# A change to a kernel

A Trainium2 kernel in raw Bass. Each change is traced through the code before it is run; then its result is given, and at the end why.

## The inputs

The reference program's inputs, by name, type and shape:

~~~text
x: float32 [16, 128, 256]
cond_2048: float32 [16, 256]
L0_cond_Wq: float32 [128, 128]
L0_cond_Wo: float32 [128, 128]
L1_cond_ada_w: float32 [256, 1536]
L1_cond_ada_b: float32 [1536]
L1_cond_qkv_w: float32 [256, 6144]
L1_cond_qkv_b: float32 [6144]
L1_cond_out_w: float32 [2048, 256]
L1_cond_out_b: float32 [256]
L1_cond_ffn_w1: float32 [256, 1024]
L1_cond_ffn_b1: float32 [1024]
L1_cond_ffn_w2: float32 [1024, 256]
L1_cond_ffn_b2: float32 [256]
~~~

## The kernel

This version passes the check below. Parts that the changes do not touch are left out, as marked.

~~~python
from contextlib import ExitStack
import concourse.bass as bass
from concourse import mybir
ALU = mybir.AluOpType
ACT = mybir.ActivationFunctionType
F32 = mybir.dt.float32
F32R = mybir.dt.float32r
I32 = mybir.dt.int32
AX_X = mybir.AxisListType.X
P = 128
B, T, DIM = 16, 128, 256
NH, DK = 8, 16
UNITS = B // 2 * 4
NEG = -1e30
H, DH = 16, 128
KT = DIM // P
# ... lines 17 to 20 left out
NG = B // GB
GT = GB * T
HP = 32
ROWS_ONE = 48
BIASES = 12 + KT + MC + KT + 3 * H
EPS = 1e-6
QKV_COLS = KT * 3 * INNER
CHUNK = 1024
# ... lines 29 to 33 left out
def wait(eng, sem, value):
    if not isinstance(value, int) or value > 0:
        eng.wait_ge(sem, value)
def build(nc, x, cond, Wq, Wo, ada_w, ada_b, qkv_w, qkv_b, out_w, out_b, ffn_w1, ffn_b1, ffn_w2, ffn_b2, consts, out):
    top = ExitStack()
    def sem(name):
        return top.enter_context(nc.semaphore(name))
    def sb(ctx, name, shape, dt=F32):
        return ctx.enter_context(nc.sbuf_tensor(name, shape, dt))
    with top:
        X = sb(top, "X", [P, B, DIM])
        w_hi = sb(top, "w_hi", [P, QKV_COLS], F32R)
        w_lo = sb(top, "w_lo", [P, QKV_COLS], F32R)
        cst = sb(top, "cst", [P, C_ID + P])
        ada = sb(top, "ada", [P, 12, B])
        gb1 = sb(top, "gb1", [P, KT, B])
        gb2 = sb(top, "gb2", [P, KT, B])
# ... lines 51 to 56 left out
        psum.append(top.enter_context(nc.psum_tensor("pair", [P, 2, 512], F32)))
        ring = top.enter_context(nc.psum_tensor("ring", [P, 4, 512], F32))
        banks = psum[0:2] + [psum[2][:, i, :] for i in range(2)] + [ring[:, i, :] for i in range(4)]
        norm1 = Norm(sem, sb, top, "one")
        dve_n1, pe_n1 = sem("dve_n1"), sem("pe_n1")
        first_block(nc, sem, sb, x, cond, Wq, Wo, ada_w, ada_b, qkv_w, qkv_b, out_b, ffn_b1, ffn_b2,
                    consts, X, w_hi, w_lo, cst, ada, gb1, gb2, bias, qkvb, qb_s, adab, ob, b2, ident, psum, ring,
                    norm1, dve_n1, pe_n1)
        kept = nc.dram_tensor("kept", (B, T, DIM), F32).ap()
        saved, act_x2, dve_x2, pe_f1 = (sem(n) for n in ("saved", "act_x2", "dve_x2", "pe_f1"))
        norm2 = Norm(sem, sb, top, "two")
        x2f = sb(top, "x2f", [P, KT, B * T])
        wo_hi = sb(top, "wo_hi", [P, H * DIM], F32R)
        wo_lo = sb(top, "wo_lo", [P, H * DIM], F32R)
        attention(nc, sem, sb, kept, saved, norm1, dve_n1, pe_n1, norm2, X, w_hi, w_lo, wo_hi, wo_lo, ada, gb1, qkvb,
                  qb_s, ident, banks, out_w, ffn_w1, ffn_w2, x2f, act_x2, dve_x2, pe_f1)
        ffn(nc, sem, sb, kept, norm2, x2f, act_x2, dve_x2, pe_f1, X, w_hi, w_lo, wo_hi, wo_lo, ada, gb2, b1, ident,
            banks, out)
class Norm:
    def __init__(self, sem, sb, ctx, tag):
# ... lines 77 to 84 left out
        self.act_sums, self.act_squares = sem(f"act_sums_{tag}"), sem(f"act_squares_{tag}")
        self.linked = sem(f"linked_{tag}")
def transposed(nc, ident, xn, half, bank):
    for k in range(KT):
# ... lines 89 to 92 left out
def row_sums(nc, norm, X, g, junk):
    for b in range(GB):
        last = nc.scalar.activation(junk(b), X[:, bass.ds(g * GB + b, 1), :].rearrange("p o d -> p (o d)"), ACT.Identity,
                                    accum_out=norm.sums[:, b:b + 1])
    last.then_inc(norm.act_sums, 1)
def row_means(dve, norm, g):
    wait(dve, norm.act_sums, g + 1)
    dve.tensor_scalar(norm.mean[:, :], norm.sums[:, :], -1.0 / DIM, None, ALU.mult).then_inc(norm.linked, 1)
def row_squares(nc, act, norm, X, g, junk):
    wait(act, norm.linked, g * LINKS + 1)
    nc.scalar.copy(norm.taken[:, :], norm.mean[:, 0:1])
    for b in range(GB):
        last = nc.scalar.activation(junk(b), X[:, bass.ds(g * GB + b, 1), :].rearrange("p o d -> p (o d)"), ACT.Square,
                                    bias=norm.mean[:, b:b + 1], accum_out=norm.squares[:, b:b + 1])
    last.then_inc(norm.act_squares, 1)
def deviations(dve, norm, g):
    wait(dve, norm.act_squares, g + 1)
    dve.tensor_scalar(norm.var[:, :], norm.squares[:, :], 1.0 / DIM, EPS, ALU.mult, ALU.add).then_inc(norm.linked, 1)
    wait(dve, norm.linked, g * LINKS + 2)
    dve.tensor_scalar(norm.half[:, :], norm.var[:, :], -0.5, None, ALU.mult)
    dve.tensor_scalar(norm.rst[:, :].bitcast(I32), norm.var[:, :].bitcast(I32), -0.5, 1597463007.0,
                      ALU.mult, ALU.add).then_inc(norm.linked, 1)
    wait(dve, norm.linked, g * LINKS + 3)
    for i in range(3):
        dve.tensor_tensor(norm.work[:, :], norm.rst[:, :], norm.rst[:, :], ALU.mult).then_inc(norm.linked, 1)
        wait(dve, norm.linked, g * LINKS + 4 + 3 * i)
        dve.tensor_tensor(norm.work[:, :], norm.work[:, :], norm.half[:, :], ALU.mult).then_inc(norm.linked, 1)
        wait(dve, norm.linked, g * LINKS + 5 + 3 * i)
        dve.scalar_tensor_tensor(norm.rst[:, :], norm.work[:, :], 1.5, norm.rst[:, :], ALU.add,
                                 ALU.mult).then_inc(norm.linked, 1)
        wait(dve, norm.linked, g * LINKS + 6 + 3 * i)
def normal_rows(dve, norm, xn, X, g):
    for b in range(GB):
        last = dve.tensor_scalar(xn(b), X[:, bass.ds(g * GB + b, 1), :].rearrange("p o d -> p (o d)"),
                                 norm.mean[:, b:b + 1], norm.rst[:, b:b + 1], ALU.add, ALU.mult)
    return last
def first_block(nc, sem, sb, x, cond, Wq, Wo, ada_w, ada_b, qkv_w, qkv_b, out_b, ffn_b1, ffn_b2,
                consts, X, w_hi, w_lo, cst, ada, gb1, gb2, bias, qkvb, qb_s, adab, ob, b2, ident, psum, ring,
                norm1, dve_n1, pe_n1):
# ... lines 132 to 137 stand in the diff
        wT = sb(ctx, "wT", [P, 2, P])
        wq_h = sb(ctx, "wq_h", [P, P], F32R)
        wq_l = sb(ctx, "wq_l", [P, P], F32R)
        identr = sb(ctx, "identr", [P, P], F32R)
        cndT = sb(ctx, "cndT", [P, KT, B])
        mb = sb(ctx, "mb", [P, 2, 512])
        rows = sb(ctx, "rows", [B, 2, DIM])
        xm = sb(ctx, "xm", [P, 512])
        xh = sb(ctx, "xh", [P, 512], F32R)
        xl = sb(ctx, "xl", [P, 512], F32R)
        qh = sb(ctx, "qh", [P, 512], F32R)
        ql = sb(ctx, "ql", [P, 512], F32R)
        QS = sb(ctx, "QS", [P, 2, 4, 512], F32R)
        KS = sb(ctx, "KS", [P, 2, 4, 512], F32R)
        mx = sb(ctx, "mx", [P, 4, 2], F32R)
        pt = sb(ctx, "pt", [P, 2, 2, 2, 512])
        V = sb(ctx, "V", [P, 2, 4, NH, HP])
        late = sb(ctx, "late", [P, 2048])
        rin = sb(ctx, "rin", [P, 2, 2 * NH])
        stage = sb(ctx, "stage", [P, 2, CHUNK])
        oT = late[:, 0:1024].rearrange("p (b n) -> p b n", b=2)
        ctxs = late[:, 1024:1536].rearrange("p (i n) -> p i n", i=4)
        ctxT = late[:, 1536:2048]
        first = pt[:, 0, :, :, :].rearrange("p a s n -> p (a s n)")
        wqo = first[:, 0:2 * P].rearrange("p (i n) -> p i n", i=2)
# ... lines 163 to 174 stand in the diff
        act_set, dve_set, set_done, pool_set, pe_wT, pe_ada, ada_done = (sem(n) for n in (
            "act_set", "dve_set", "set_done", "pool_set", "pe_wT", "pe_ada", "ada_done"))
        pool_m, pool_x, pe_q, act_q1, dve_ql, pe_v, act_v = (sem(n) for n in (
            "pool_m", "pool_x", "pe_q1", "act_q1", "dve_ql", "pe_v", "act_v"))
        pe_s, dve_max, pe_sh, act_exp, pe_pv = (sem(n) for n in ("pe_s", "dve_max", "pe_sh", "act_exp", "pe_pv"))
        act_o, pe_oT, dve_rin, dve_ctx, pe_ctxT, act_ctxT, pe_out, dve_x, act_hi, pool_lo = (sem(n) for n in (
# ... lines 181 to 186 stand in the diff
            g, r = divmod(n - lag, 4)
            return g if r == 0 and 0 <= g < NGR else None
# ... lines 189 to 198 stand in the diff
                        sp.wait_ge(l_q[g % 2], LQ * (g // 2))
                    sp.wait_ge(act_q1, g + 1)
                    for c in (0, 2):
# ... lines 202 to 208 stand in the diff
                        for s in range(2):
# ... lines 210 to 257 stand in the diff
                        if c < CHUNKS:
                            weights(c)
            @block.gpsimd
            def _(pool):
# ... lines 262 to 268 stand in the diff
                    wait(pool, pool_m, 2 * g + 1)
                    wait(pool, pe_q, g)
                    pool.tensor_copy(xh[:, :], xm[:, :]).then_inc(pool_m, 1)
# ... lines 272 to 291 stand in the diff
                def project(g):
                    wait(pe, pool_x, g + 1)
                    wait(pe, act_v, max(g - 1, min(g, 1)))
                    if g == 2:
                        pe.wait_ge(act_q1, 2)
                        pe.wait_ge(dve_ql, 2)
                    products(nc, vbank[:, :], lambda k: wq_h[:, :], lambda k: wq_l[:, :], lambda k: xh[:, :],
                             lambda k: xl[:, :], True, True, range(1)).then_inc(pe_q, 1)
                def values(g):
                    taken = min(g + 2, NGR) if g else 1
                    wait(pe, act_q1, taken)
                    wait(pe, dve_ql, taken)
                    for bk in range(4):
                        last = nc.tensor.matmul(vbank[:, bk * P:(bk + 1) * P],
                                                X[:, 2 * g + bk // 2, bk % 2 * P:(bk % 2 + 1) * P], wT[:, 0, :],
                                                start=True, stop=True)
                    last.then_inc(pe_v, 1)
                def modulations(part):
                    for m in range(3 * part, 3 * part + 3):
                        for k in range(KT):
                            last = nc.tensor.matmul(tbank[:, m * B:(m + 1) * B], aw[k][:, m * P:(m + 1) * P],
                                                    cndT[:, k, :], start=(k == 0), stop=(k == KT - 1))
                    last.then_inc(pe_ada, 1)
# ... lines 315 to 321 stand in the diff
                            r = slice(64 * s, 64 * s + ROWS_ONE + 1)
                            k0 = b * 256 + kt * P
                            last = nc.tensor.matmul(ring[:, 2 * b + s, kt * 256:kt * 256 + 256],
                                                    KS[r, g % 2, j, k0:k0 + P], QS[r, g % 2, j, b * 256:b * 256 + 256],
                                                    start=(kt == 0), stop=True, skip_group_check=True)
                            if kt == 1:
                                last.then_inc(pe_s, 1)
                def shift(n, b):
                    for s in range(2):
                        wait(pe, dve_max, 4 * n + 2 * b + s + 1)
                        for qt in range(2):
                            out = ring[:, 2 * b + s, :].rearrange("p (k q) -> p k q", k=2)[:, :, qt * P:(qt + 1) * P]
                            last = nc.tensor.matmul(out, mx[:, 2 * b + s, qt:qt + 1].to_broadcast([P, P]),
                                                    identr[:, None, :].to_broadcast([P, 2, P]),
                                                    start=False, stop=True, skip_group_check=True)
                        last.then_inc(pe_sh, 1)
                def pv(n, kt):
                    g, j = divmod(n, 4)
                    col = j % 2 * 256
                    for b in range(2):
                        for s in range(2):
                            row = (2 * s + b) * HP
                            last = nc.tensor.matmul(O[row:row + HP, j // 2, col:col + 256],
                                                    V[:, g % 2, b * 2 + kt, 2 * j + s, :],
                                                    pt[:, n % 2, b, s, kt * 256:kt * 256 + 256],
                                                    start=(kt == 0), stop=(kt == 1))
# ... lines 348 to 354 stand in the diff
                    last = nc.tensor.transpose(tbank[:, 256 + k * B:256 + (k + 1) * B], cnd[:, k * P:(k + 1) * P],
                                               ident[0:B, 0:B])
                last.then_inc(pe_wT, 1)
                pe.wait_ge(act_set, 1)
                pe.wait_ge(dve_set, 1)
                project(0)
                values(0)
                project(1)
# ... lines 363 to 375 stand in the diff
                        g = tail_of(n, 5 + t)
                        if g is not None:
                            wait(pe, act_o, 2 * g + t + 1)
                            if t == 0:
                                wait(pe, dve_x, g)
                                if g == 0:
                                    pe.wait_ge(ada_done, 1)
                            else:
                                wait(pe, dve_ctx, 2 * g + 1)
                            for qt in range(2):
                                for jj in range(2):
                                    last = nc.tensor.transpose(tbank[:, (2 * qt + jj) * P:(2 * qt + jj + 1) * P],
# ... lines 388 to 398 left out
                        nc.tensor.matmul(tbank[:, :], wT[:, 1, :], ctxT, start=True, stop=True).then_inc(pe_out, 1)
                    if n % 4 == 2 and n // 4 + 2 < NGR:
                        project(n // 4 + 2)
                    if n % 4 == 3 and n // 4 + 1 < NGR:
                        values(n // 4 + 1)
                    if 0 <= n - 1 < UNITS:
                        if (n - 1) % 4 == 0:
                            wait(pe, act_v, (n - 1) // 4 + 1)
                        if (n - 1) % 2 == 0:
                            wait(pe, act_o, (n - 1) // 2 - 1)
                        wait(pe, act_exp, 4 * n)
                        pv(n - 1, 0)
# ... lines 411 to 418 stand in the diff
                        pe.wait_ge(dve_n1, 1)
                        pe.wait_ge(act_exp, 4 * UNITS)
                        for half in range(2):
# ... lines 422 to 427 stand in the diff
                nc.scalar.copy(wq_h[:, :], tbank[:, 0:P]).then_inc(act_set, 1)
                def queries(g):
                    wait(act, pe_q, g + 1)
                    if g:
                        act.wait_ge(l_qd[(g - 1) % 2], LG * ((g - 1) // 2 + 1))
                    nc.scalar.copy(qh[:, :], vbank[:, :]).then_inc(act_q1, 1)
                def values(g):
                    wait(act, pe_v, g + 1)
                    if g == 0:
                        act.wait_ge(pool_set, 1)
                    nc.scalar.copy(V[:, g % 2, :, :, 0:DK],
                                   vbank[:, :].rearrange("p (k h d) -> p k h d", k=4, h=NH)).then_inc(act_v, 1)
                def exponentials(n, b):
# ... lines 441 to 444 left out
                    for s in range(2):
                        wait(act, pe_sh, 4 * n + 2 * b + s + 1)
                        nc.scalar.activation(pt[:, n % 2, b, s, :], ring[:, 2 * b + s, :], ACT.Exp,
                                             scale=DK ** -0.5).then_inc(act_exp, 1)
                def sums(g, half):
# ... lines 450 to 454 left out
                    nc.scalar.copy(oT[:, half, :], O[:, half, :]).then_inc(act_o, 1)
# ... lines 456 to 458 left out
                for n in range(LAST + 1):
                    if 0 <= n - 1 < UNITS:
                        exponentials(n - 1, 1)
                    if n % 4 == 2 and n // 4 + 2 < NGR:
                        queries(n // 4 + 2)
                    g = tail_of(n, 4)
                    if g is not None:
                        sums(g, 0)
                    g = tail_of(n, 5)
                    if g is not None:
                        sums(g, 1)
                    g = tail_of(n, 7)
                    if g is not None:
                        wait(act, pe_ctxT, g + 1)
# ... lines 473 to 482 stand in the diff
                        act.wait_ge(pool_x, NGR)
                        act.wait_ge(l_q[(NGR - 1) % 2], LQ * (NGR // 2))
                        act.wait_ge(dve_x, 2)
                        row_sums(nc, norm1, X, 0, normal)
                    if n == UNITS - 3:
                        row_squares(nc, act, norm1, X, 0, normal)
            @block.vector
            def _(dve):
                count = [0]
                def chain(ins):
                    count[0] += 1
# ... lines 494 to 500 left out
                        wait(dve, pe_s, 4 * n + 2 * b + s + 1)
                        dve.tensor_reduce(mx[:, 2 * b + s, :], ring[:, 2 * b + s, :].rearrange("p (k q) -> p k q", k=2),
                                          AX_X, ALU.max, negate=True).then_inc(dve_max, 1)
                def modulated():
                    dve.wait_ge(pe_ada, 4)
                    chain(dve.tensor_copy(bias[:, :], tbank[:, 12 * B:12 * B + BIASES]))
                    chain(dve.tensor_tensor(ada[:, :, :], tbank[:, 0:12 * B].rearrange("p (m b) -> p m b", m=12),
                                            adab[:, :, None].to_broadcast([P, 12, B]), ALU.add))
                    chain(dve.tensor_scalar(ada[:, 2:4, :], ada[:, 2:4, :], 1.0, None, ALU.add))
                    chain(dve.tensor_scalar(ada[:, 8:10, :], ada[:, 8:10, :], 1.0, None, ALU.add))
                    chain(dve.tensor_tensor(gb1[:, :, :], ada[:, 4:6, :], ob[:, :, None].to_broadcast([P, KT, B]),
                                            ALU.mult))
# ... lines 513 to 518 stand in the diff
                dve.tensor_copy(cndT[:, :, :], tbank[:, 256:256 + KT * B].rearrange("p (k n) -> p k n", k=KT))
                dve.tensor_copy(wT[:, :, :], tbank[:, 0:256].rearrange("p (i n) -> p i n", i=2)).then_inc(dve_set, 1)
                low(0)
                low(1)
                for n in range(LAST + 1):
                    if n < UNITS:
                        maxima(n, 0)
                    if n == 1:
                        modulated()
                    if n % 4 == 2 and n // 4 + 2 < NGR:
                        low(n // 4 + 2)
                    for t in range(2):
                        g = tail_of(n, 5 + t)
                        if g is not None:
                            wait(dve, pe_oT, 2 * g + t + 1)
                            ov = tbank[:, :].rearrange("p (h d) -> p h d", d=HP)
                            dve.reciprocal(rin[:, t, :], ov[:, :, DK]).then_inc(dve_rin, 1)
# ... lines 536 to 539 left out
                            for b in range(2):
                                last = dve.tensor_tensor(
                                    ctxs[:, 2 * b:2 * b + 2, 64 * t:64 * t + 64].rearrange("p q (y e) -> p q y e", y=4),
                                    ov_b[:, :, :, b, 0:DK], rin_b[:, :, :, b, None].to_broadcast([P, 2, 4, DK]),
                                    ALU.mult)
                            last.then_inc(dve_ctx, 1)
                    g = tail_of(n, 8)
                    if g is not None:
                        wait(dve, pe_out, g + 1)
                        xg = X[:, 2 * g:2 * g + 2, :]
                        dve.tensor_tensor(xg, tbank[:, :].rearrange("p (b d) -> p b d", b=2), xg,
                                          ALU.add).then_inc(dve_x, 1)
# ... lines 552 to 555 left out
                    if n == UNITS:
                        deviations(dve, norm1, 0)
                        normal_rows(dve, norm1, normal, X, 0).then_inc(dve_n1, 1)
def products(nc, bank, w_hi, w_lo, x_hi, x_lo, start, stop, ks):
    terms = [(w, x, k) for k in ks for w, x in ((w_hi, x_hi), (w_hi, x_lo), (w_lo, x_hi))]
# ... lines 561 to 563 left out
def split_input(w_hi, w_lo):
    return [w[:, X2_COL:X2_COL + KT * B * T].rearrange("p (k t) -> p k t", k=KT) for w in (w_hi, w_lo)]
def hidden(nc, bank, w_hi, w_lo, gn, cn):
    x2 = split_input(w_hi, w_lo)
    return products(nc, bank[:, :],
                    lambda k: w_hi[:, FFN_BLOCKS[k] + cn * P:FFN_BLOCKS[k] + (cn + 1) * P],
                    lambda k: w_lo[:, FFN_BLOCKS[k] + cn * P:FFN_BLOCKS[k] + (cn + 1) * P],
                    lambda k: x2[0][:, k, bass.ds(gn * GT, GT)],
                    lambda k: x2[1][:, k, bass.ds(gn * GT, GT)], True, True, range(KT))
def attention(nc, sem, sb, kept, saved, norm1, dve_n1, pe_n1, norm2, X, w_hi, w_lo, wo_hi, wo_lo, ada, gb1, qkvb,
# ... lines 574 to 577 left out
    with ExitStack() as ctx:
        x1f = sb(ctx, "x1f", [P, KT, GT])
        x1h = sb(ctx, "x1h", [P, KT, GT], F32R)
        x1l = sb(ctx, "x1l", [P, KT, GT], F32R)
# ... lines 582 to 588 left out
        yg = sb(ctx, "yg", [P, KT, GT])
# ... lines 590 to 595 left out
        (act_x1, dve_x1, pe_q, act_q, pe_k, act_k, pe_vv, dve_v, pe_sc, dve_mx, act_ex, dve_ri, pool_p, pe_pt, dve_pt,
         pe_o, act_oh, dve_ol, pe_y, act_y, dve_y, pe_yt, dve_xa, act_m1, dve_m1, dve_n2, pe_n2,
         act_m2, dve_m2, l_ffn, act_fhi, pool_flo, l_wo, act_wo, pool_wo) = (sem(n) for n in (
# ... lines 599 to 603 left out
        def run(eng, step):
# ... lines 605 to 607 left out
            with eng.Fori(1, NG - 1) as g:
# ... lines 609 to 621 left out
        with nc.Block() as block:
            @block.sync
            def _(sp):
                sp.dma_start(kept.rearrange("b p d -> p b d"), X[:, :, :]).then_inc(saved, 16)
                w2 = ffn_w2.rearrange("(c p) n -> p c n", p=P)
                outw_v = out_w.rearrange("(h p) n -> p h n", p=P)
                for i in range(8):
                    if i:
                        sp.wait_ge(pool_wo, i)
                    sp.dma_start(raw[:, :].rearrange("p (h n) -> p h n", h=2), outw_v[:, 2 * i:2 * i + 2, :]
                                 ).then_inc(l_wo, 16)
                sp.wait_ge(pool_wo, 8)
                for i in range(8):
                    if i:
                        sp.wait_ge(pool_flo, i)
                    k, half = divmod(i, 2)
                    if k < KT:
                        sp.dma_start(raw[:, :], ffn_w1[k * P:(k + 1) * P, half * 512:half * 512 + 512]
                                     ).then_inc(l_ffn, 16)
                    else:
                        c = (i - 2 * KT) * 2
                        sp.dma_start(raw[:, :].rearrange("p (c n) -> p c n", n=DIM), w2[:, c:c + 2, :]
                                     ).then_inc(l_ffn, 16)
            @block.tensor
            def _(pe):
                pe.wait_ge(act_m1, 1)
                pe.wait_ge(dve_m1, 1)
                def project(bank, part, hd):
                    def w(t):
                        return lambda k: t[:, k * 3 * INNER + part * INNER + hd * DH:
                                           k * 3 * INNER + part * INNER + (hd + 1) * DH]
                    return products(nc, bank[:, :], w(w_hi), w(w_lo), lambda k: x1h[:, k, :], lambda k: x1l[:, k, :],
                                    True, True, range(KT))
                def step(g, h):
# ... lines 656 to 669 left out
                    if isinstance(g, int) and g == NG and h == 0:
                        hidden(nc, Kb, w_hi, w_lo, 0, 1).then_inc(pe_f1, 1)
                    if n is not None:
# ... lines 673 to 675 left out
                        for b in range(GB):
                            t = slice(b * T, (b + 1) * T)
# ... lines 678 to 693 left out
                    if isinstance(g, int) and g == NG - 1 and h == H - 1:
# ... lines 695 to 697 left out
                        hidden(nc, Qb, w_hi, w_lo, 0, 0).then_inc(pe_f1, 1)
                    if h in (2, 3) and group(g - 1):
# ... lines 700 to 703 left out
                        for b in range(2):
                            for d in range(KT):
# ... lines 706 to 715 left out
                    if nxt is not None:
                        project(Kb, 1, hn).then_inc(pe_k, 1)
                        wait(pe, dve_v, nxt)
                        for i in range(2):
                            b = 2 * (hn % 2) + i
                            c0 = 2 * INNER + hn // 2 * 2 * DH
                            last = products(nc, Vb[:, i * 2 * DH:(i + 1) * 2 * DH],
                                            lambda k: x1h[:, k, b * T:(b + 1) * T],
                                            lambda k: x1l[:, k, b * T:(b + 1) * T],
                                            lambda k: w_hi[:, k * 3 * INNER + c0:k * 3 * INNER + c0 + 2 * DH],
                                            lambda k: w_lo[:, k * 3 * INNER + c0:k * 3 * INNER + c0 + 2 * DH],
                                            True, True, range(KT))
                        last.then_inc(pe_vv, 1)
                    if prev is not None:
# ... lines 730 to 736 left out
                        for d in range(KT):
# ... lines 738 to 743 left out
            def _(act):
                def modulate(dst, b0, scale, shift, done, bank=Tb):
                    for k in range(KT):
                        for b in range(2):
                            last = nc.scalar.activation(dst(k, b), bank[:, (2 * k + b) * P:(2 * k + b + 1) * P],
# ... lines 749 to 753 left out
                def step(g, h):
                    n, prev, nxt = unit(g, h, 0), unit(g, h, -1), unit(g, h, 1)
                    hn = (h + 1) % H
                    if h == H - 1 and group(g + 1):
# ... lines 758 to 760 left out
                        nc.scalar.copy(x1h[:, :, :], x1f[:, :, :]).then_inc(act_x1, 1)
# ... lines 762 to 768 left out
                    if isinstance(g, int) and g == NG - 1 and h == H - 1:
                        act.wait_ge(pe_vv, UN)
                        act.wait_ge(dve_m2, NG - 1)
                        nc.scalar.copy(split_input(w_hi, w_lo)[0][:, :, 0:GT], x2f[:, :, 0:GT]).then_inc(act_x2, 1)
# ... lines 773 to 801 left out
                    if group(g) and group(g + 1):
                        if h == N1[0] - 4:
                            if group(g - 1):
                                wait(act, pe_yt, 2 * g)
                            row_sums(nc, norm1, X, g + 1, xn)
                        if h == N1[0] - 3:
                            row_squares(nc, act, norm1, X, g + 1, xn)
                    if group(g) and group(g - 1):
                        if h == N2[0] - 4:
# ... lines 811 to 813 left out
                            row_sums(nc, norm2, X, g - 1, xn)
                        if h == N2[0] - 3:
                            row_squares(nc, act, norm2, X, g - 1, xn)
                    if isinstance(g, int) and (g == -1 or (g == 0 and h < 7)):
                        i = h + 1 if g == 0 else 0
                        act.wait_ge(l_wo, 16 * (i + 1))
                        nc.scalar.copy(wo_hi[:, i * 512:(i + 1) * 512], raw[:, :]).then_inc(act_wo, 1)
                    if isinstance(g, int) and g == NG - 1 and h >= H - 8:
# ... lines 822 to 826 left out
                        nc.scalar.copy(w_hi[:, c0:c0 + 512], raw[:, :]).then_inc(act_fhi, 1)
                run(act, step)
            @block.vector
            def _(dve):
                def modulate(dst, b0, scale, shift, done):
                    for k in range(KT):
                        for b in range(2):
                            last = dve.tensor_scalar(dst(k, b), Tb[:, (2 * k + b) * P:(2 * k + b + 1) * P],
                                                     ada[:, scale + k, bass.ds(b0 + b, 1)],
                                                     ada[:, shift + k, bass.ds(b0 + b, 1)], ALU.mult, ALU.add)
# ... lines 837 to 839 left out
                def step(g, h):
# ... lines 841 to 849 left out
                    if h == 1 and group(g - 1):
                        wait(dve, pe_y, H * g)
                        for b in range(GB):
                            last = dve.tensor_scalar(yg[:, 1, b * T:(b + 1) * T], Yb[1][:, b * T:(b + 1) * T],
                                                     ada[:, 5, bass.ds((g - 1) * GB + b, 1)],
                                                     gb1[:, 1, bass.ds((g - 1) * GB + b, 1)], ALU.mult, ALU.add)
                        last.then_inc(dve_y, 1)
                    if n is not None:
# ... lines 858 to 860 left out
                        if isinstance(g, int) and g == NG - 1 and h == H - 1:
                            dve.wait_ge(act_x2, 1)
                            x2 = split_input(w_hi, w_lo)
# ... lines 864 to 867 left out
                    if prev is not None:
                        wait(dve, act_oh, prev + 1)
                        dve.scalar_tensor_tensor(ol[:, :], Ob[:, :], qkvb[:, 2, (h - 1) % H:(h - 1) % H + 1],
                                                 oh[:, :].bitcast(F32), ALU.add, ALU.subtract).then_inc(dve_ol, 1)
# ... lines 872 to 878 left out
                    if h in (2, 3) and group(g - 1):
# ... lines 880 to 882 left out
                        xg = X[:, bass.ds((g - 1) * GB + 2 * (h - 2), 2), :]
                        dve.tensor_tensor(xg, Tb[:, :].rearrange("p (b d) -> p b d", b=2), xg,
                                          ALU.add).then_inc(dve_xa, 1)
# ... lines 886 to 889 left out
                    if group(g) and group(g + 1):
# ... lines 891 to 894 left out
                        if h == N1[0] - 1:
                            normal_rows(dve, norm1, xn, X, g + 1).then_inc(dve_n1, 1)
                    if group(g) and group(g - 1):
# ... lines 898 to 901 left out
                        if h == N2[0] - 1:
                            normal_rows(dve, norm2, xn, X, g - 1).then_inc(dve_n2, 1)
                run(dve, step)
            @block.gpsimd
            def _(pool):
                def step(g, h):
                    n = unit(g, h, 0)
                    if n is not None:
                        wait(pool, dve_ri, n + 1)
                        pool.tensor_tensor(probs[:, h % 2, :, :], probs[:, h % 2, :, :],
                                           rinv[:, h % 2, :, None].to_broadcast([P, GB, T]),
                                           ALU.mult).then_inc(pool_p, 1)
# ... lines 914 to 919 left out
                    if isinstance(g, int) and g == NG - 1 and h >= H - 8:
# ... lines 921 to 923 left out
                        pool.tensor_tensor(w_lo[:, c0:c0 + 512], raw[:, :], w_hi[:, c0:c0 + 512].bitcast(F32),
                                           ALU.subtract).then_inc(pool_flo, 1)
                run(pool, step)
def ffn(nc, sem, sb, kept, norm2, x2f, act_x2, dve_x2, pe_f1, X, w_hi, w_lo, wo_hi, wo_lo, ada, gb2, b1, ident, banks,
# ... lines 928 to 930 left out
    x2 = split_input(w_hi, w_lo)
    hid = [w[:, 0:4 * GT].rearrange("p (s t) -> p s t", s=4) for w in (wo_hi, wo_lo)]
    with ExitStack() as ctx:
        hf = sb(ctx, "hf", [P, 2, GT])
        yg = sb(ctx, "yg2", [P, KT, GT])
        xk = sb(ctx, "xk", [P, B, DIM])
# ... lines 937 to 939 left out
        l_xk = sem("l_xk")
        dve_n, pe_n, act_m, dve_m = (sem(n) for n in ("dve_n", "pe_n", "act_m", "dve_m"))
        act_g, act_hh, dve_hl, pe_f2, act_y2, dve_y2, pe_y2t, dve_xo, stored = (
            sem(n) for n in ("act_g", "act_hh", "dve_hl", "pe_f2", "act_y2", "dve_y2",
                             "pe_y2t", "dve_xo", "stored"))
        def run(eng, step):
# ... lines 946 to 949 left out
            with eng.Fori(1, NG - 1) as g:
# ... lines 951 to 963 left out
        with nc.Block() as block:
            @block.tensor
            def _(pe):
                def step(g, c):
# ... lines 968 to 970 left out
                    if nxt is not None and not (isinstance(g, int) and g == -1):
# ... lines 972 to 974 left out
                        hidden(nc, Hb[c % 2], w_hi, w_lo, gn, cn).then_inc(pe_f1, 1)
                    if m is not None:
# ... lines 977 to 980 left out
                        for d in range(KT):
                            c0 = FFN_BLOCKS[KT + c // 4] + c % 4 * DIM + d * P
                            last = products(nc, Yb[d][:, :], lambda k: w_hi[:, c0:c0 + P],
                                            lambda k: w_lo[:, c0:c0 + P], lambda k: hid[0][:, c % 4, :],
                                            lambda k: hid[1][:, c % 4, :], c == 0, c == MC - 1, range(1))
                        last.then_inc(pe_f2, 1)
                    if c == 1 and group(g - 1):
                        wait(pe, act_y2, g)
                        wait(pe, dve_y2, g)
                        for b in range(GB):
                            for d in range(KT):
# ... lines 992 to 995 left out
                    if isinstance(g, int) and g == 0 and c == 7:
                        pe.wait_ge(dve_n, 1)
                        for b in range(GB):
                            for k in range(KT):
# ... lines 1000 to 1004 left out
            def _(act):
                def split(g):
                    nc.scalar.copy(x2[0][:, :, bass.ds(g * GT, GT)], x2f[:, :, bass.ds(g * GT, GT)]
                                   ).then_inc(act_x2, 1)
                def step(g, c):
# ... lines 1010 to 1017 left out
                    if nxt is not None:
# ... lines 1019 to 1024 left out
                        nc.scalar.copy(hid[0][:, cn % 4, :], hf[:, c % 2, :]).then_inc(act_hh, 1)
                    if isinstance(g, int) and g == 0 and c == 1:
                        row_sums(nc, norm2, X, NG - 1, xn)
                    if isinstance(g, int) and g == 0 and c == 2:
                        row_squares(nc, act, norm2, X, NG - 1, xn)
                    if isinstance(g, int) and g == 0 and c == 7:
                        act.wait_ge(pe_n, 1)
                        for b in range(GB):
                            t0 = (NG - 1) * GT + b * T
                            last = nc.scalar.activation(x2f[:, 0, t0:t0 + T], Nb[0][:, b * T:(b + 1) * T],
                                                        ACT.Identity, bias=ada[:, 6, B - GB + b:B - GB + b + 1],
                                                        scale=ada[:, 8, B - GB + b:B - GB + b + 1])
# ... lines 1037 to 1043 left out
            def _(dve):
# ... lines 1045 to 1049 left out
                def step(g, c):
                    if c == 0 and group(g - 1):
                        wait(dve, pe_f2, MC * g)
                        for b in range(GB):
                            last = dve.tensor_scalar(yg[:, 1, b * T:(b + 1) * T], Yb[1][:, b * T:(b + 1) * T],
                                                     ada[:, 11, bass.ds((g - 1) * GB + b, 1)],
                                                     gb2[:, 1, bass.ds((g - 1) * GB + b, 1)], ALU.mult, ALU.add)
# ... lines 1057 to 1063 left out
                    if c == 1 and group(g - 1):
                        wait(dve, pe_y2t, g)
                        for i in range(2):
                            xg = X[:, bass.ds((g - 1) * GB + 2 * i, 2), :]
                            last = dve.tensor_tensor(xg, Tb[i][:, :].rearrange("p (b d) -> p b d", b=2), xg, ALU.add)
# ... lines 1069 to 1071 left out
                    if isinstance(g, int) and g == 0:
# ... lines 1073 to 1076 left out
                        if c == 6:
                            normal_rows(dve, norm2, xn, X, NG - 1).then_inc(dve_n, 1)
                        if c == 7:
                            dve.wait_ge(pe_n, 1)
                            for b in range(GB):
                                t0 = (NG - 1) * GT + b * T
                                last = dve.tensor_scalar(x2f[:, 1, t0:t0 + T], Nb[1][:, b * T:(b + 1) * T],
                                                         ada[:, 9, B - GB + b:B - GB + b + 1],
                                                         ada[:, 7, B - GB + b:B - GB + b + 1], ALU.mult, ALU.add)
                            last.then_inc(dve_m, 1)
                    if c == 2 and group(g):
                        dve.wait_ge(l_xk, 16)
                        xg = X[:, bass.ds(g * GB, GB), :]
                        dve.tensor_tensor(xg, xk[:, bass.ds(g * GB, GB), :], xg, ALU.add)
                run(dve, step)
            @block.sync
            def _(sp):
                sp.dma_start(xk[:, :, :], kept.rearrange("b p d -> p b d")).then_inc(l_xk, 16)
                for g in range(NG):
                    sp.wait_ge(dve_xo, g + 1)
                    sp.dma_start(out[g * GB:(g + 1) * GB].rearrange("b p d -> p b d"),
                                 X[:, g * GB:(g + 1) * GB, :]).then_inc(stored, 16)
                sp.wait_ge(stored, 16 * NG)
# ... lines 1100 to 1102 left out
def constants(np):
# ... lines 1104 to 1106 left out
    for r in (0, 64):
        c[r + DK:r + 2 * DK, C_AQ] = -1.0
        c[r + 2 * DK:r + 3 * DK, C_AK] = -1.0
        one = r + ROWS_ONE
        c[one:one + 2, C_BH] = c[one:one + 2, C_AQ] = c[one:one + 2, C_AK] = 1.0
        c[one, C_CA], c[one, C_CB] = -NEG * DK ** 0.5, NEG * DK ** 0.5
        c[one + 1, C_RA], c[one + 1, C_CA], c[one + 1, C_CB] = 0.0, 0.0, 1.0
    return c
def kernel(**inputs):
# ... lines 1116 to 1121 left out
    for name in _INS:
        a = _np.ascontiguousarray(inputs[name])
        arrays[f"in_{name}_dram"] = a
        args.append(nc.dram_tensor(f"in_{name}_dram", a.shape, _mybir.dt.from_np(a.dtype), kind="ExternalInput").ap())
    arrays["stack_constants"] = constants(_np)
    args.append(nc.dram_tensor("stack_constants", (P, C_ID + P), F32, kind="ExternalInput").ap())
    out = nc.dram_tensor("out_dram", (B, T, DIM), F32, kind="ExternalOutput").ap()
# ... lines 1129 to 1131 left out
~~~

## The check

Each version is built for the chip and then run in the instruction-level simulator with its race detector on. The run must end, and the outputs must be finite and agree with the reference within bounds. A version can fail by a data race, a semaphore race, a deadlock, NaN or inf, wrong values, a read of memory that it has not written, or a refusal by the build. The simulator fills memory that was never written with NaN and refuses most reads of bytes that still belong to an earlier tile.

## Change 1, to the kernel above

~~~diff
--- before.py
+++ after.py
@@ -132,6 +132,7 @@
     NGR = UNITS // 4
     LAST = 4 * (NGR - 1) + 8
     LQ, LG = 10 * 16, 3 * 16
+    SPLIT0 = 4
     vbank, tbank = psum[0], psum[1]
     O = psum[2]
     with ExitStack() as ctx:
@@ -163,12 +164,12 @@
         cnd = first[0:B, 512:512 + DIM]
         bias_rows = first[0:BIASES, 1024:1024 + P]
         aw = [late[:, 0:6 * DIM], pt[:, 1, :, :, :].rearrange("p a s n -> p (a s n)")[:, 0:6 * DIM]]
-        l_cst, l_small, l_w, l_x0, l_x1, l_x, l_ada = (sem(n) for n in (
-            "l_cst", "l_small", "l_w", "l_x0", "l_x1", "l_x", "l_ada"))
+        l_cst, l_small, l_w, l_ada = (sem(n) for n in ("l_cst", "l_small", "l_w", "l_ada"))
         l_mb = [sem("l_mb0"), sem("l_mb1")]
         l_q = [sem("l_q0"), sem("l_q1")]
         l_qd = [sem("l_qd0"), sem("l_qd1")]
-        l_nb, pool_nb = sem("l_nb"), sem("pool_nb")
+        l_nb, dve_rows, l_cnd, l_head = (sem(n) for n in ("l_nb", "dve_rows", "l_cnd", "l_head"))
+        l_xp = [sem("l_xp0"), sem("l_xp1")]
         qd = nc.dram_tensor("qd", (2, NH, 3, DK, 512), F32).ap()
         rowd = nc.dram_tensor("rowd", (2, B, DIM), F32).ap()
         l_st = [sem("l_st0"), sem("l_st1")]
@@ -181,6 +182,10 @@
             "act_o", "pe_oT", "dve_rin", "dve_ctx", "pe_ctxT", "act_ctxT", "pe_out", "dve_x", "act_hi", "pool_lo"))
         qkv_v = qkv_w.rearrange("(k p) n -> p k n", p=P)
         CHUNKS = QKV_COLS // CHUNK
+        def pair(eng, g):
+            src = cond[2 * g:2 * g + 2, :].rearrange("b d -> (b d)").partition_broadcast(P)
+            eng.dma_start(X[:, 2 * g:2 * g + 2, :], x[2 * g:2 * g + 2].rearrange("b p d -> p b d")).then_inc(l_xp[g % 2], 16)
+            eng.dma_start(mb[:, g % 2, :], src).then_inc(l_mb[g % 2], 16)
         def normal(b):
             return mb[:, b // 2, b % 2 * DIM:(b % 2 + 1) * DIM]
         def tail_of(n, lag):
@@ -189,10 +194,8 @@
         with nc.Block() as block:
             @block.sync
             def _(sp):
-                def mask(g):
-                    wait(sp, pool_x, g - 1)
-                    src = cond[2 * g:2 * g + 2, :].rearrange("b d -> (b d)").partition_broadcast(P)
-                    sp.dma_start(mb[:, g % 2, :], src).then_inc(l_mb[g % 2], 16)
+                def pool_free(g):
+                    sp.wait_ge(pool_x, g - 1)
                 def gather(g):
                     q = qd[g % 2]
                     if g >= 2:
@@ -202,7 +205,7 @@
                         sp.dma_start(q[:, c], qh[:, :].bitcast(F32)).then_inc(l_qd[g % 2], 16)
                     sp.wait_ge(dve_ql, g + 1)
                     sp.dma_start(q[:, 1], ql[:, :].bitcast(F32)).then_inc(l_qd[g % 2], 16)
-                def spread(g):
+                def mask_rows(g):
                     wait(sp, pe_s, 16 * (g - 1))
                     for dst, src in ((QS, rowd[0]), (KS, rowd[1])):
                         row = src[2 * g:2 * g + 2, :].rearrange("(o b) d -> o (b d)", o=1)
@@ -210,48 +213,41 @@
                             r = 64 * s + ROWS_ONE
                             sp.dma_start(dst[r:r + 1, g % 2, :, :].bitcast(F32),
                                          row[:, None, :].to_broadcast([1, 4, 512])).then_inc(l_q[g % 2], 16)
+                def spread(g, units, landed):
                     v = qd[g % 2].rearrange("(j s) c d n -> s (c d) j n", s=2)
                     sp.wait_ge(l_qd[g % 2], LG * (g // 2 + 1))
                     for s in range(2):
                         for dst, r, c, n in ((KS, 0, 1, 2), (KS, 2, 0, 1), (QS, 0, 0, 3)):
                             r = 64 * s + r * DK
-                            sp.dma_start(dst[r:r + n * DK, g % 2, :, :].bitcast(F32),
-                                         v[s, DK * c:DK * (c + n)]).then_inc(l_q[g % 2], 16)
+                            sp.dma_start(dst[r:r + n * DK, g % 2, units, :].bitcast(F32),
+                                         v[s, DK * c:DK * (c + n), units]).then_inc(landed, 16)
                 def weights(c):
                     if c >= 2:
                         sp.wait_ge(pool_lo, 2 * (c - 1))
                     k, n = divmod(c, 3 * INNER // CHUNK)
                     sp.dma_start(stage[:, c % 2, :], qkv_v[:, k, n * CHUNK:(n + 1) * CHUNK]).then_inc(l_st[c % 2], 16)
-                sp.dma_start(X[:, 0:2, :], x[0:2].rearrange("b p d -> p b d")).then_inc(l_x0, 16)
-                mask(0)
+                pair(sp, 0)
                 sp.dma_start(wqo[:, 0, :], Wq).then_inc(l_w, 16)
                 sp.dma_start(cst[:, :], consts).then_inc(l_cst, 16)
-                sp.dma_start(cnd, cond).then_inc(l_w, 16)
-                sp.dma_start(wqo[:, 1, :], Wo).then_inc(l_w, 16)
-                mask(1)
-                sp.dma_start(X[:, 2:4, :], x[2:4].rearrange("b p d -> p b d")).then_inc(l_x1, 16)
-                for k in range(KT):
-                    sp.dma_start(aw[k], ada_w[k * P:(k + 1) * P, :]).then_inc(l_ada, 16)
-                sp.wait_ge(pool_nb, 1)
+                sp.wait_ge(dve_rows, 1)
                 sp.dma_start(rowd.rearrange("t b d -> b t d"), rows[:, :, :]).then_inc(l_nb, 16)
+                sp.wait_ge(l_nb, 16)
+                mask_rows(0)
                 gather(0)
-                row = 0
-                for src in (ada_b, out_b, ffn_b1, ffn_b2, qkv_b):
-                    n = src.shape[0] // P
-                    sp.dma_start(bias_rows[row:row + n, :], src.rearrange("(n p) -> n p", p=P)).then_inc(l_small, 16)
-                    row += n
-                sp.wait_ge(l_nb, 16)
-                spread(0)
-                sp.dma_start(X[:, 4:B, :], x[4:B].rearrange("b p d -> p b d")).then_inc(l_x, 16)
-                mask(2)
+                spread(0, slice(0, 2), l_head)
+                spread(0, slice(2, 4), l_q[0])
                 gather(1)
+                pool_free(2)
+                pair(sp, 2)
                 weights(0)
                 weights(1)
                 for g in range(NGR):
                     if g + 1 < NGR:
-                        spread(g + 1)
+                        mask_rows(g + 1)
+                        spread(g + 1, slice(0, 4), l_q[(g + 1) % 2])
                     if g + 3 < NGR:
-                        mask(g + 3)
+                        pool_free(g + 3)
+                        pair(sp, g + 3)
                     if g + 2 < NGR:
                         gather(g + 2)
                     for c in (2 * g + 2, 2 * g + 3):
@@ -262,7 +258,7 @@
                 def masked(g):
                     wait(pool, pool_x, g)
                     wait(pool, l_mb[g % 2], 16 * (g // 2 + 1))
-                    pool.wait_ge((l_x0, l_x1, l_x)[min(g, 2)], 16)
+                    pool.wait_ge(l_xp[g % 2], 16 * (g // 2 + 1))
                     pool.tensor_tensor(xm[:, :].rearrange("p (b d) -> p b d", b=2), X[:, 2 * g:2 * g + 2, :],
                                        mb[:, g % 2, :].rearrange("p (b d) -> p b d", b=2),
                                        ALU.mult).then_inc(pool_m, 1)
@@ -272,20 +268,18 @@
                     wait(pool, pool_m, 2 * g + 2)
                     pool.tensor_tensor(xl[:, :], xm[:, :], xh[:, :].bitcast(F32), ALU.subtract).then_inc(pool_x, 1)
                 masked(0)
-                pool.wait_ge(l_w, 48)
-                pool.tensor_copy(rows[:, 0, :], cnd)
-                pool.tensor_scalar(rows[:, 1, :], cnd, -NEG * DK ** 0.5, NEG * DK ** 0.5, ALU.mult, ALU.add).then_inc(pool_nb, 1)
                 pool.memset(V[:, :, :, :, DK + 1:HP], 0.0)
                 pool.memset(V[:, :, :, :, DK:DK + 1], 1.0).then_inc(pool_set, 1)
                 masked(1)
                 for n in range(UNITS):
                     if n % 4 == 0 and n // 4 + 2 < NGR:
                         masked(n // 4 + 2)
-                    if n < 2 * CHUNKS:
-                        wait(pool, act_hi, n + 1)
-                        pool.tensor_tensor(w_lo[:, n * 512:(n + 1) * 512],
-                                           stage[:, n // 2 % 2, n % 2 * 512:n % 2 * 512 + 512],
-                                           w_hi[:, n * 512:(n + 1) * 512].bitcast(F32),
+                    i = n - SPLIT0
+                    if 0 <= i < 2 * CHUNKS:
+                        wait(pool, act_hi, i + 1)
+                        pool.tensor_tensor(w_lo[:, i * 512:(i + 1) * 512],
+                                           stage[:, i // 2 % 2, i % 2 * 512:i % 2 * 512 + 512],
+                                           w_hi[:, i * 512:(i + 1) * 512].bitcast(F32),
                                            ALU.subtract).then_inc(pool_lo, 1)
             @block.tensor
             def _(pe):
@@ -315,7 +309,11 @@
                 def scores(n, b):
                     g, j = divmod(n, 4)
                     if j == 0 and b == 0:
-                        pe.wait_ge(l_q[g % 2], LQ * (g // 2 + 1))
+                        if g == 0:
+                            pe.wait_ge(l_head, 6 * 16)
+                        wait(pe, l_q[g % 2], 4 * 16 if g == 0 else LQ * (g // 2 + 1))
+                    if g == 0 and j == 2 and b == 0:
+                        pe.wait_ge(l_q[0], LQ)
                     wait(pe, act_exp, 4 * (n - 1) + 2 * b + 2)
                     for kt in range(2):
                         for s in range(2):
@@ -348,7 +346,8 @@
                     if kt == 1:
                         last.then_inc(pe_pv, 1)
                 pe.wait_ge(l_cst, 16)
-                pe.wait_ge(l_w, 48)
+                pe.wait_ge(l_w, 32)
+                pe.wait_ge(l_cnd, 16)
                 for i in range(2):
                     nc.tensor.transpose(tbank[:, i * P:(i + 1) * P], wqo[:, i, :], ident)
                 for k in range(KT):
@@ -363,13 +362,11 @@
                 pe.wait_ge(l_small, 80)
                 nc.tensor.transpose(tbank[:, 12 * B:12 * B + BIASES], bias_rows, ident[0:BIASES, 0:BIASES])
                 pe.wait_ge(l_ada, 32)
-                modulations(0)
-                modulations(1)
+                for part in range(4):
+                    modulations(part)
                 for n in range(LAST + 1):
                     if n < UNITS:
                         scores(n, 0)
-                    if n == 0:
-                        modulations(2)
                     if 0 <= n - 1 < UNITS:
                         shift(n - 1, 1)
                     for t in range(2):
@@ -411,8 +408,6 @@
                     if n < UNITS:
                         shift(n, 0)
                         scores(n, 1)
-                    if n == 0:
-                        modulations(3)
                     if 0 <= n - 1 < UNITS:
                         pv(n - 1, 1)
                     if n == UNITS + 1:
@@ -422,6 +417,16 @@
                             transposed(nc, ident, normal, half, (vbank, ring[:, 0, :])[half]).then_inc(pe_n1, 1)
             @block.scalar
             def _(act):
+                act.dma_start(cnd, cond).then_inc(l_cnd, 16)
+                act.dma_start(wqo[:, 1, :], Wo).then_inc(l_w, 16)
+                pair(act, 1)
+                for k in range(KT):
+                    act.dma_start(aw[k], ada_w[k * P:(k + 1) * P, :]).then_inc(l_ada, 16)
+                row = 0
+                for src in (ada_b, out_b, ffn_b1, ffn_b2, qkv_b):
+                    n = src.shape[0] // P
+                    act.dma_start(bias_rows[row:row + n, :], src.rearrange("(n p) -> n p", p=P)).then_inc(l_small, 16)
+                    row += n
                 act.wait_ge(l_cst, 16)
                 nc.scalar.copy(identr[:, :], ident)
                 act.wait_ge(pe_wT, 1)
@@ -473,10 +478,11 @@
                         nc.scalar.copy(ctxT, tbank[:, :]).then_inc(act_ctxT, 1)
                     if n % 4 == 3 and n // 4 + 1 < NGR:
                         values(n // 4 + 1)
-                    if n < 2 * CHUNKS:
-                        wait(act, l_st[n // 2 % 2], 16 * (n // 4 + 1))
-                        nc.scalar.copy(w_hi[:, n * 512:(n + 1) * 512],
-                                       stage[:, n // 2 % 2, n % 2 * 512:n % 2 * 512 + 512]).then_inc(act_hi, 1)
+                    i = n - SPLIT0
+                    if 0 <= i < 2 * CHUNKS:
+                        wait(act, l_st[i // 2 % 2], 16 * (i // 4 + 1))
+                        nc.scalar.copy(w_hi[:, i * 512:(i + 1) * 512],
+                                       stage[:, i // 2 % 2, i % 2 * 512:i % 2 * 512 + 512]).then_inc(act_hi, 1)
                     if n < UNITS:
                         exponentials(n, 0)
                     if n == UNITS - 4:
@@ -513,6 +519,10 @@
                     chain(dve.tensor_tensor(gb2[:, :, :], ada[:, 10:12, :], b2[:, :, None].to_broadcast([P, KT, B]),
                                             ALU.mult))
                     dve.tensor_scalar(qb_s[:, :], qkvb[:, 0, :], SC, None, ALU.mult).then_inc(ada_done, 1)
+                dve.wait_ge(l_cnd, 16)
+                dve.tensor_copy(rows[:, 0, :], cnd)
+                dve.tensor_scalar(rows[:, 1, :], cnd, -NEG * DK ** 0.5, NEG * DK ** 0.5, ALU.mult,
+                                  ALU.add).then_inc(dve_rows, 1)
                 dve.wait_ge(pe_wT, 1)
                 dve.wait_ge(act_set, 1)
                 dve.tensor_tensor(wq_l[:, :], tbank[:, 0:P], wq_h[:, :].bitcast(F32), ALU.subtract)
~~~

### Trace

1. The diff, in order.
   - `SPLIT0 = 4` is new and shifts the weight split.
   - `l_x0`, `l_x1`, `l_x` and `pool_nb` go. `dve_rows`, `l_cnd`, `l_head` and `l_xp[2]` are new.
   - `pair(eng, g)` loads `X[:, 2g:2g+2]` on `l_xp[g % 2]` and `mb[:, g % 2]` on `l_mb[g % 2]`.
   - On SP, `mask` becomes `pool_free`. `spread` is cut into `mask_rows(g)` and `spread(g, units, landed)`, and the prologue is reordered.
   - On GpSimd, the `rows` work leaves and the split index becomes `i = n - 4`.
   - On PE, `scores` gets new waits (`l_head`, `l_q[0]` at 64 then 160), the `cnd` wait moves to `l_cnd`, and all modulations run before the loop.
   - On ACT, DMAs are issued for `cnd`, `Wo`, pair 1, `aw` and the bias rows, and the split is shifted.
   - On DVE, `rows` is built from `cnd`.

2. Do `l_xp` and `l_mb` ever hold two loads in flight? Pair 0 (SP) and pair 1 (ACT) use different slots. Pair 2 follows `pool_free(2)`, which is `pool_x >= 1`. That count comes from the end of `masked(0)`, after Pool waited for 16 on both slot-0 semaphores. Pair 3 follows `pool_x >= 2`, and pair 7 follows `pool_x >= 6`. `masked(g)` waits for `16 * (g // 2 + 1)`, which is 16 for g=0 and 64 for g=7. Each step of 16 is consumed before the next DMA on that slot is issued, so every count has one meaning.

3. Who orders the late X loads for the other readers? `values(g)` on PE reads X after `act_q1 >= min(g+2, NGR)`. That follows `pe_q`, which follows `pool_x`, which follows `l_xp`. For g=0, `act_q1 >= 1` reaches `l_xp[0]` by the same chain. ACT's `row_sums` waits for `pool_x >= NGR`, and DVE's residual add touches an earlier pair. These reads are covered.

4. Rows on DVE: `cnd` is waited on through `l_cnd`. Both writes are fp32 SBUF on partitions 0..15, legal for VectorE. SP waits for `dve_rows >= 1`, attached to the second of two DVE instructions, and the Trainium skill's PSUM page describes VectorE's queue as strict FIFO. `cnd` lies in `pt[:, 0]`, which `exponentials(0, 0)` overwrites. That exponential follows `pe_sh`, which follows the scores, `mask_rows`, `l_nb` and `dve_rows` only if the scores really wait for the mask rows; step 7 takes that up.

5. ACT prologue: the DMAs carry no waits, so they cannot block. `l_w` now gets 16 from SP and 16 from ACT, and PE waits for 32, the total. `l_ada` 32 and `l_small` 5 × 16 = 80 are totals too. Are `aw` and `bias_rows` overwritten early? `aw[1]` is in `pt[:, 1]`, first written by exponentials of unit 1 after a `pe_sh` that PE issues later than every modulation. The modulations overwrite `tbank` only after `act_set` and `dve_set`. DVE's `modulated` waits for `pe_ada` 4, and the first tail transposes wait for `ada_done`. That order holds.

6. Can the shifted split deadlock SP? In iteration g, `weights(2g+3)` waits for `pool_lo >= 4g+4`, reached at i = 4g+3, so n = 4g+7 on Pool and ACT. ACT at n = 4g+7 needs unit 4g+6 scored, which is group g+1. It also needs `values(g+2)`, hence `act_q1 >= g+4`, hence `gather(g+2)` and `pair(g+3)`. SP issues `mask_rows(g+1)`, `spread(g+1)`, `pair(g+3)` and `gather(g+2)` in iteration g ahead of those weights. For g=0 this means n = 7, needing group 1 and pair 3, both already issued. A middle trip, g=3, needs group 4 at n = 19, also issued. The count of splits rests on a constant among the omitted lines, but the `i` condition is identical on ACT and Pool. No cycle appears.

7. Now `l_q[0]`. For group 0, SP issues `mask_rows(0)`: two tensors × two s = 4 DMAs, 64 on `l_q[0]`. Next comes `gather(0)`. `spread(0, slice(0, 2), l_head)` adds 6 × 16 = 96 on `l_head`. `spread(0, slice(2, 4), l_q[0])` then adds 96 on `l_q[0]`. The total is 160 = `LQ`, so the wait at `j == 2` for `LQ` is a full count.
   The earlier wait is different: `wait(pe, l_q[g % 2], 4 * 16 if g == 0 else ...)` asks for 64 out of the 160. Does it mean that the four mask rows have landed? Only if the other 96 cannot begin until then.

8. What could put the mask rows first? After `mask_rows(0)`, SP waits in `gather(0)` for `act_q1` and `dve_ql`, and in `spread` for `l_qd[0] >= 48`. None of these counts an increment of the mask-row DMAs. The printed `gather` wait on `l_q` is under `if g >= 2`. PE's `l_head >= 96` counts only the increments of the six head DMAs. Having one issuing queue does not order the increments on `l_q[0]`: the Trainium skill's DMA page says completion is not FIFO per issuing engine. It also warns that when DMAs in flight share a semaphore, an intermediate value can be filled by the later ones.
   The mask rows write single-partition destinations, while the spreads use 16, 32 or 48 partitions, so they may run on different numbers of engines. Four of the tail's six DMAs can supply 64 by themselves, or partial increments from several can mix.

9. What is exposed? PE's `scores(0, 0)` reads `KS[r, 0, 0, ...]` and `QS[r, 0, 0, ...]` with `r` from 64s to 64s+48 inclusive, so row `64s + ROWS_ONE` is read, the one the mask rows write. If 64 came from the tail, this wait does not order those bytes before the matmul. `l_nb` was waited on by SP before the mask DMAs were issued, which orders their source but not their landing. The old code waited once for the full 160.

10. Later trips: group 1 uses `l_q[1]` with all 160. Group 2 adds to `l_q[0]` only after `pe_s >= 16`, past PE's wait for 160, and then asks for 320. Those waits are unambiguous. Only the group 0 wait for 64 is partial.

11. Weighing: loads, rows, modulations and the split hold up. The partial wait at 64 can be met by either of two unordered sets of increments on every schedule as far as ordering goes, even if the mask rows usually arrive first. The forecast is a semaphore race at the `l_q[0]` wait, with an unordered SBUF read of the mask rows as the second possible report.

Verdict before the run: it fails with a semaphore race (chance of passing: 8 in 100).

### Result

The version failed with a semaphore race.

~~~text
SemaphoreRace: PE (I-423) waits for semaphore $111 l_q0 >= 64, which can be met by SP (I-59) (incremented it to 16), SP (I-60) (incremented it to 32), SP (I-61) (incremented it to 48), SP (I-62) (incremented it to 64) and also by SP (I-78) (incremented it to 112), SP (I-79) (incremented it to 128), SP (I-80) (incremented it to 144), SP (I-81) (incremented it to 160): on hardware the wait may pass after either.
~~~

## Trying a fix

Steps 7 to 9 found this fault. PE I-423 waits for `l_q0 >= 64`; SP I-59 to I-62 are the four mask-row DMAs, and SP I-78 to I-81 belong to the tail `spread`. A repair must keep the tail's increments behind the mask rows' 64.

~~~diff
--- before.py
+++ after.py
@@ -236,4 +236,5 @@
                 gather(0)
                 spread(0, slice(0, 2), l_head)
+                sp.wait_ge(l_q[0], 4 * 16)
                 spread(0, slice(2, 4), l_q[0])
                 gather(1)
~~~

SP now issues no tail DMA until the four mask rows have landed, so 64 on `l_q[0]` can only mean those rows, for SP and PE alike. The total stays 160, so every `LQ` count holds. The mask-row DMAs wait only on `l_nb`, already met, so no cycle arises, and the head spread is still issued first. The remaining risk is a second fault in the reordered prologue that this message hid. Chance of passing: 88 in 100.

The patched version passed the check.

The pass confirms that the new SP wait leaves `l_q[0] >= 64` one meaning; the patched version was not run on a chip. The patch cures the fault: PE's counts stay as the change set them, and the head spread is still issued first. It puts one more wait in front of SP's later issues, `gather(1)` included. A separate semaphore for these four DMAs, with the `l_q[0]` counts restated, would avoid that. So the words before the run, that a repair must keep the tail's increments behind the mask rows' 64, are too strict: that holds only while both batches share `l_q[0]` and PE waits for 64.

## Why change 1 failed

The deciding rule is in the Trainium skill's DMA page: completion is not FIFO per issuing engine, and DMAs in flight on one semaphore can fill each other's count. An increment that a wait does not count is safe when it is ordered after that wait or after the increments that the wait counted. Before the change PE's one wait for `LQ` took group 0's whole total.

PE's first scores read row `64 * s + ROWS_ONE`, and the wait for 64 does not by itself show that it has landed.

The trace in hindsight. The forecast before the run was right. Steps 7 and 8 decided it, and both hold: 64 of 160 on `l_q[0]`, with no wait between the batches that counts the mask rows' increments.

One condition in step 4 is false: it lets the exponential follow `l_nb` and `dve_rows` only if the scores wait for the mask rows. SP waits for `dve_rows` and `l_nb` before it issues the six head DMAs, and the scores wait for all 96 on `l_head`. So `cnd` is overwritten after DVE has read it whether or not the mask rows have landed.

Step 6 rested partly on left-out constants, and its count of splits stays open. In the patched version 64 on `l_q[0]` shows that the mask rows landed. Its pass supports the conclusions of steps 2 to 6 and the order in step 10 for the simulator, since it keeps those lines and counts.

To carry over. When a change splits one full-count DMA wait into stages, check for each stage that every increment its count leaves out is ordered after that wait or after the increments that it counts. Where neither holds, the count names no particular DMA.
